# A change to a kernel

A Trainium2 kernel in raw Bass. Each change is traced through the code before it is run; then its result is given, and at the end why.

## The inputs

The reference program's inputs, by name, type and shape:

~~~text
L0_attn_x: float32 [16, 512, 256]
L0_attn_Wq: float32 [256, 256]
L0_attn_bq: float32 [256]
L0_attn_Wk: float32 [256, 256]
L0_attn_bk: float32 [256]
L0_attn_Wv: float32 [256, 256]
L0_attn_bv: float32 [256]
L0_attn_gamma: float32 [256]
L0_attn_beta: float32 [256]
L0_ffn_router_w: float32 [8, 256]
L0_ffn_experts_bias: float32 [8]
L0_ffn_w1: float32 [8, 256, 512]
L0_ffn_w3: float32 [8, 256, 512]
L0_ffn_w2: float32 [8, 512, 256]
L0_ffn_sw1: float32 [1, 256, 512]
L0_ffn_sw3: float32 [1, 256, 512]
L0_ffn_sw2: float32 [1, 512, 256]
~~~

## The kernel

This version passes the check below. Parts that the changes do not touch are left out, as marked.

~~~python
from contextlib import ExitStack
import concourse.bass as bass
from concourse import mybir
ALU = mybir.AluOpType
ACT = mybir.ActivationFunctionType
AX_X = mybir.AxisListType.X
F32 = mybir.dt.float32
R32 = mybir.dt.float32r
BF16 = mybir.dt.bfloat16
U32 = mybir.dt.uint32
I32 = mybir.dt.int32
P = 128
# ... lines 13 to 22 left out
def await_(engine, sem, count):
    if not isinstance(count, int) or count > 0:
        engine.wait_ge(sem, count)
# ... lines 26 to 30 left out
def weight_piece(q, raw, up, down):
    if q < 4:
        a, c = q // 2, q % 2
        n = up[0].shape[-1]
        return up[0][:, a, c], up[1][:, a, c], raw[:, a, n * c:n * (c + 1)]
# ... lines 36 to 39 left out
def chain(engine, sem, per_batch):
    at = [0, 0]
    def begin(batch):
        at[:] = [batch, 0]
    def mark(ins):
        at[1] += 1
        ins.then_inc(sem, 1)
    def link(ins):
        mark(ins)
        engine.wait_ge(sem, at[0] * per_batch + at[1])
# ... lines 50 to 56 stand in the diff
    NT = S // P
    NC = C // P
    HT = H // NC
    E = t["rw"].shape[0]
    NPAIR = len(PART_PAIRS)
    ROW_MASK = NPAIR * D
    ROWS_S = ROW_MASK + 1
    ROWS_ST = ROWS_S + 2
# ... lines 65 to 71 left out
    WHOLE, HALVES = routed_chunks(B * S, E, S)
    CHUNKS = WHOLE + HALVES
    STRIDE = region_rows(B * S, S)
    part_scr = nc.dram_tensor("part_scr", (2, 3, NC, P, S), BF16, kind="Internal").ap()
    mask_scr = nc.dram_tensor("mask_scr", (2, S), BF16, kind="Internal").ap()
    with ExitStack() as ctx:
# ... lines 78 to 81 left out
        def sem(name):
            return ctx.enter_context(nc.semaphore(name))
# ... lines 84 to 93 left out
        wv = [sb(f"wv_{s}", [P, NC, C + E], R32) for s in "hl"]
# ... lines 95 to 102 left out
        xhl = plan["high"][:]
# ... lines 104 to 116 left out
        NH = t["sw1"].shape[2] // P
        with nc.sbuf_tensor("sw_raw", [P, 3, NC * NH * P], F32) as sw_raw:
            pass
        with ExitStack() as lent:
            def lend(name, shape, dt=F32):
                return lent.enter_context(nc.sbuf_tensor(name, shape, dt))
            sw_hid = [lend(f"sw_hid_{k}", [P, NH, S], R32) for k in "hl"]
            sw_up = [lend("sw_up", [P, 2, NC, NH * P], R32), plan["low"]]
            sw_sil, sw_hf = lend("sw_sil", [P, 2, S]), lend("sw_hf", [P, 2, S])
            sw_down = [lend(f"sw_down_{k}", [P, NH, C], R32) for k in "hl"]
# ... lines 127 to 142 left out
        chunk_at_i, chunk_at = sb("chunk_at_i", [P, CHUNKS], I32), sb("chunk_at", [P, 3, CHUNKS])
        free = x_sb[:].rearrange("p t c -> p (t c)")
        after = free[:, 0:CHUNKS * (E - 1)].rearrange("p (r e) -> p r e", e=E - 1)
        chunk_f = free[:, 2 * C:2 * C + 6 * CHUNKS].rearrange("p (a r) -> p a r", r=CHUNKS)
# ... lines 147 to 156 left out
        (w_in, rows_in, consts, consts_dve, w_cut, rw_ps, rw_cut, setup_sem, bcol_ps, bcol_ok, pads, x_in,
         a_ready, sq_done, s1_ready, mk_ready, xt_ps, xh_done, xl_done, xn_stored, cleared,
         qk_ps, qf_ready, r1_done, b1_done, b2_done, v_ps, v_out, vaug_done, mk_out,
         mk_stored, s_scored, s_max, st_scored, exp_done, pv_done, ot_copied, o_ps, o_normed,
         y_stored, chain_ln, chain_small, chain_mask, mean_part, mean_ready, var_part, r0_ready, d1_ready, r1_ready, root_ready,
         rd_ready, mask_part, mask_sum, ones_ready, chain_rest, chain_norm, chain_quot, q_ready, normed,
         both_ready, ranks_ready, ranks_read, routes_ready, table_ready, chain_route, chain_table, filled, gate_differs, gate_grown) = [sem(n) for n in (
             "w_in rows_in consts consts_dve w_cut rw_ps rw_cut setup_sem bcol_ps bcol_ok pads x_in a_ready "
             "sq_done s1_ready mk_ready xt_ps xh_done xl_done xn_stored cleared qk_ps "
             "qf_ready r1_done b1_done b2_done v_ps v_out vaug_done mk_out mk_stored s_scored s_max "
             "st_scored exp_done pv_done ot_copied o_ps o_normed y_stored chain_ln chain_small chain_mask mean_part mean_ready var_part r0_ready d1_ready r1_ready root_ready "
# ... lines 168 to 175 stand in the diff
                "qk_written", "aug_loaded", "neg_high", "neg_low", "nm_ready", "neg_loaded", "row_in", "scattered"))
        AUG_DMAS = 2 * NPAIR + 2
        NEG_DMAS = 2 * QUARTERS
        s_units = []
        for half_ in range(2):
            for q in reversed(range(NT)):
                keys = P * (q + 1)
                heads = S // keys
# ... lines 184 to 218 left out
        TILE_ORDER = [t_ + NC * w for t_ in range(NC) for w in range(2)]
        AT_BEST = (1, 2, 3, 4, 6, 7)
        AT_RANK = 36
        AT_READ, AT_SLOT = 38, (4, 5)
        AT_BEST_LAST = (2, 3, 4, 5, 6, 7)
        AT_RANK_LAST = 10
        AT_READ_LAST, AT_SLOT_LAST = 11, (12, 13)
        AT_TABLE = (6, 7, 8, 9, 10, 11)
# ... lines 227 to 232 stand in the diff
        AT_SW_H, AT_SW_HL = (23, 26, 0, 1), (27, 28)
        AT_ONES = 25
        def group_at(i):
            return (i - 2) // GB if i >= 2 and (i - 2) % GB == 0 and i < B else None
        def scattered_in(i):
            if i >= B - 2:
                return {B - 2: [B - 5, B - 4, B - 3], B - 1: [B - 2, B - 1]}.get(i, [])
            return [i - 3] if i >= 3 else []
# ... lines 241 to 251 left out
        def _(sp):
            end_reg = ctx.enter_context(sp.register("end"))
            wst = qf[:].rearrange("p a (c n) -> p a c n", c=NC)
            def load_x(b):
                sp.dma_start(x_sb[:], t["x"][b].rearrange("(t p) c -> p t c", p=P)).then_inc(x_in, 16)
            load_x(0)
# ... lines 258 to 267 left out
            for a, (n, rows_) in enumerate((("sw1", C), ("sw3", C), ("sw2", 2 * C))):
                sp.dma_start(sw_raw[:, a].rearrange("p (c n) -> p c n", c=rows_ // P),
                             t[n][0].rearrange("(c p) n -> p c n", p=P)).then_inc(sw_in, 16)
            def store_norm(b):
                await_(sp, normed, b + 1)
                sp.dma_start(xn_dram[b].rearrange("(t p) c -> p t c", p=P), xn[:]).then_inc(xn_stored, 16)
            def fetch(b):
                await_(sp, scattered[b % 2], 16 * 2 * NT * (b // 2))
                await_(sp, xn_stored, 16 * (b + 1))
                sp.dma_start(xrow[:, b % 2], xn_dram[b].rearrange("(t p) c -> p t c", p=P)).then_inc(row_in[b % 2], 16)
            def fill_ends(experts):
                await_(sp, table_ready, 1)
                for e in experts:
                    sp.reg_load(end_reg, carry_i[0:1, e:e + 1])
                    end = sp.snap(end_reg)
                    sp.dma_start(expert_rows[bass.ds(end, S), :].rearrange("(t p) c -> p t c", p=P), zeros.to_broadcast([P, NT, C])
# ... lines 284 to 299 left out
            def load_early_rows():
                sp.dma_start(plan["raw"][:, 3 * 4 * C:].rearrange("p (t c) -> p t c", c=C),
                             xn_dram[1].rearrange("(t p) c -> p t c", p=P)).then_inc(plan["x_in"], 16)
# ... lines 303 to 307 left out
            def load_aug(b, par, tt):
                if b < 2:
                    await_(sp, pads, b + 1)
                if b == 1 and tt == 0:
                    await_(sp, sw_copied, 2)
# ... lines 313 to 329 left out
            def body(i, par, tail, attend, maxima, project, norm):
                if i == 0:
                    await_(sp, sw_copied, 2)
                    sp.dma_start(first_results[0].rearrange("(t p) c -> p t c", p=P), sw_out[:]).then_inc(sw_stored, 16)
                if i == 1:
                    await_(sp, sw_stored, 16)
# ... lines 336 to 345 left out
                if tail:
                    await_(sp, o_normed, GROUPS * i)
                    sp.dma_start(part_dram[i - 1].rearrange("(t p) c -> p t c", p=P), y[:]).then_inc(y_stored, 16)
                if project:
                    store_norm(i + 2)
                if norm and (not isinstance(i, int) or i + 4 < B):
                    await_(sp, a_ready, i + 4)
                    load_x(i + 4)
                if project:
# ... lines 355 to 357 left out
                if project:
                    if attend:
                        await_(sp, st_scored, NU * i + NU2)
                    load_aug(i + 2, par, 0)
                    store_parts(i + 2, 1)
                for b in scattered_in(i)[2:]:
                    fetch(b)
                if i == B - 2:
                    load_early()
# ... lines 367 to 372 stand in the diff
                    fill_ends(range(E))
            iterations(sp, body)
            await_(sp, xn_stored, 16 * B)
            await_(sp, y_stored, 16 * B)
        @block.gpsimd
        def _(pool):
            gp = nc.gpsimd
# ... lines 380 to 399 left out
            def scatter(b, tiles):
                await_(pool, routes_ready, b // GB + 1)
                await_(pool, row_in[b % 2], 16 * (b // 2 + 1))
                for n in tiles:
                    for k in range(2):
                        at = plan["slot"][:, k, NT * b + n:NT * b + n + 1]
                        gp.indirect_dma_start(expert_rows, bass.IndirectOffsetOnAxis(ap=at, axis=0), xrow[:, b % 2, n],
# ... lines 407 to 494 left out
            def shared_hid_low(m):
                await_(pool, sw_hh, m + 1)
                gp.tensor_tensor(sw_hid[1][:, m], sw_hf[:, m % 2], sw_hid[0][:, m].bitcast(F32), ALU.subtract
                                 ).then_inc(sw_hl_late, 1)
            def body(i, par, tail, attend, maxima, project, norm):
# ... lines 500 to 508 left out
                if project:
# ... lines 510 to 515 left out
                if project:
# ... lines 517 to 520 left out
                if project:
# ... lines 522 to 526 left out
                if project:
# ... lines 528 to 535 left out
                if i == -2:
                    for m in range(2, NH):
# ... lines 538 to 546 left out
        def _(act):
# ... lines 548 to 550 left out
                w = S - P * j
                await_(act, st_scored, NU * b + u + 1)
                if u == first_unit[g, j]:
                    await_(act, pv_done, NPV * b + PAIRS * (g - 1) + j // 2 + 1)
                fn(pT[j][:, h:h + heads], unit_view(column_bank(b, u), heads, w), ACT.Exp).then_inc(exp_done, 1)
            def copy_out(b, g):
                await_(act, pv_done, NPV * b + PAIRS * (g + 1))
                await_(act, o_ps, GROUPS * b + g - 1)
# ... lines 559 to 564 stand in the diff
                await_(act, bcol_ok, 1)
                await_(act, qk_ps, 2 * NC * b + k + 1)
                if k == 0:
                    await_(act, b2_done, 2 * NC * b)
                await_(act, qk_written[k // 2], 32 * b)
                scale = float(D) ** -0.5 if u < NC else 1.0
                fn(parts[:, 0, u], misc[K_BANK[k]][:], ACT.Relu, bias=bcol[:, u:u + 1], scale=scale)
                fn(qf[:, u], misc[K_BANK[k]][:], ACT.Relu, bias=bcol[:, u:u + 1], scale=scale).then_inc(qf_ready, 1)
# ... lines 573 to 582 left out
            def shared_high():
                await_(act, sw_in, 48)
                await_(act, rw_ps, 1)
                for q in range(SW_PIECES):
                    high, _, raw = sw_piece(q)
                    fn(high, raw, ACT.Copy).then_inc(sw_high, 1)
            def shared_silu(m):
                await_(act, sw_gu_ready, m + 1)
                if m >= 2:
                    await_(act, sw_h, m - 1)
                fn(sw_sil[:, m % 2], sw_gu[m % 2][0][:], ACT.Silu).then_inc(sw_silu, 1)
            def shared_out(h):
                await_(act, sw_y_ready, h + 1)
                fn(sw_out[:, 2 * h:2 * h + 2], sw_y, ACT.Copy).then_inc(sw_copied, 1)
            def shared_hid(m):
                await_(act, sw_h, m + 1)
# ... lines 599 to 604 stand in the diff
                await_(act, plan["w_in"], 48)
                fn(high, raw, ACT.Copy).then_inc(plan["w_high"], 1)
            def body(i, par, tail, attend, maxima, project, norm):
                for s in range(NU):
                    if attend:
                        exps(i, s)
                    if s == AT_COPY[3] and tail:
                        copy_out(i - 1, 3)
                    if i == -1 and s == 0:
                        for m in range(2, NH):
# ... lines 615 to 622 left out
                    if s in AT_X and project:
                        x_high(i + 2, AT_X.index(s))
                    if s in AT_K and project:
                        tile_out(i + 2, AT_K.index(s))
                    if s in AT_SECOND and project:
# ... lines 628 to 638 left out
                    if i == -2:
                        for m in range(NH):
# ... lines 641 to 656 left out
        def _(dve):
# ... lines 658 to 716 left out
            def shared_low(pieces):
                for q in pieces:
                    high, low, raw = sw_piece(q)
                    await_(dve, sw_high, q + 1)
                    vec.tensor_tensor(low, raw, high.bitcast(F32), ALU.subtract).then_inc(sw_low, 1)
            def shared_h(m):
                await_(dve, sw_silu, m + 1)
                if m >= 2:
                    await_(dve, sw_hl, m - 1)
                vec.tensor_tensor(sw_hf[:, m % 2], sw_sil[:, m % 2], sw_gu[m % 2][1][:], ALU.mult).then_inc(sw_h, 1)
            def shared_hid_low(m):
                await_(dve, sw_hh, m + 1)
                vec.tensor_tensor(sw_hid[1][:, m], sw_hf[:, m % 2], sw_hid[0][:, m].bitcast(F32), ALU.subtract
                                  ).then_inc(sw_hl, 1)
# ... lines 731 to 814 left out
            def x_low(b, c):
                await_(dve, xh_done, NC * b + c + 1)
                vec.tensor_tensor(xhl[:, 1, c], misc[1 - c][:], xhl[:, 0, c].bitcast(F32), ALU.subtract
                                  ).then_inc(xl_done, 1)
# ... lines 819 to 957 left out
            def table_lookup(at, kind, skip, dst):
                shape = [P, CHUNKS, E - 1]
                ends, skip = (r[:, 0:E - 1].rearrange("p (o e) -> p o e", o=1).to_broadcast(shape)
                              for r in (ends_at[:, kind], skip))
                at = at.rearrange("p (r o) -> p r o", o=1).to_broadcast(shape)
                table(vec.tensor_tensor(after, at, ends, ALU.is_ge))
                table(vec.tensor_reduce(chunk_f[:, dst], after, AX_X, ALU.add))
                table(vec.tensor_tensor(after, after, skip, ALU.mult))
                table(vec.tensor_reduce(chunk_f[:, dst + 1], after, AX_X, ALU.add))
# ... lines 967 to 1008 left out
            def body(i, par, tail, attend, maxima, project, norm):
                for s in range(NU):
# ... lines 1011 to 1021 left out
                    if project:
                        if i == -2 and s == 0:
                            for c in range(NC):
                                x_low(i + 2, c)
                        if i > -2 and s in AT_X_LOW:
                            x_low(i + 2, AT_X_LOW.index(s))
# ... lines 1028 to 1033 left out
                    if group_at(i) is not None:
                        pick_experts(group_at(i), s, AT_BEST if project else AT_BEST_LAST)
                        if s == (AT_READ if project else AT_READ_LAST):
                            group_ranks(group_at(i))
                        if not project and s in AT_SLOT_LAST:
# ... lines 1039 to 1107 left out
                    if i == -1:
                        for m in range(2, NH):
# ... lines 1110 to 1113 left out
        def _(pe):
# ... lines 1115 to 1128 left out
            def transposes(b, c):
                for i in range(NT):
                    last = tp(misc[1 - c][:, P * i:P * (i + 1)], xn[:, i, P * c:P * (c + 1)], identf[:])
                last.then_inc(xt_ps, 1)
            def project_tile(b, k):
                u = TILE_ORDER[k]
                for c in range(NC):
                    last = three(misc[K_BANK[k]][:], [w[:, c, u] for w in wqk], [xhl[:, a, c] for a in range(2)],
                                 c == 0, c == NC - 1)
                last.then_inc(qk_ps, 1)
            def values(b, q):
                for c in range(NC):
                    last = three(misc[V_BANK[q]][:, 0:C + E], [xhl[:, a, c, P * q:P * (q + 1)] for a in range(2)],
                                 [w[:, c] for w in wv], c == 0, c == NC - 1)
                last.then_inc(v_ps, 1)
            def shared_up(m):
                await_(pe, sw_low, 4)
                if m >= 2:
                    await_(pe, sw_h, m - 1)
                for a in range(2):
                    for c in range(NC):
                        last = three(sw_gu[m % 2][a][:], [sw_up[k][:, a, c, P * m:P * (m + 1)] for k in range(2)],
                                     [xhl[:, k, c] for k in range(2)], c == 0, c == NC - 1)
                last.then_inc(sw_gu_ready, 1)
            def shared_down(h):
                await_(pe, sw_low, SW_PIECES)
                await_(pe, sw_hl, 2)
                await_(pe, sw_hl_late, 2)
                await_(pe, sw_copied, h)
                for i in range(2):
                    q = 2 * h + i
                    for m in range(NH):
                        last = three(sw_y[:, i], [sw_hid[k][:, m, P * q:P * (q + 1)] for k in range(2)],
                                     [sw_down[k][:, m] for k in range(2)], m == 0, m == NH - 1)
                last.then_inc(sw_y_ready, 1)
            def row_scores(b, par, u):
                if b == 0 and u == 2:
                    await_(pe, sw_h, NH)
# ... lines 1167 to 1196 left out
            def weigh(b, par, g, pair):
                if (g, pair) == (0, 0):
                    await_(pe, vaug_done, b + 1)
                    if b == 0:
                        await_(pe, sw_copied, 2)
# ... lines 1202 to 1224 left out
            def body(i, par, tail, attend, maxima, project, norm):
                for s in range(NU):
# ... lines 1227 to 1233 left out
                    if project:
# ... lines 1235 to 1246 left out
                        if s == AT_K[0]:
                            await_(pe, xl_done, NC * (b + 1))
# ... lines 1249 to 1261 left out
                    if s == AT_ROWS[0] and attend:
                        if project:
                            await_(pe, qf_ready, 2 * NC * b + 3)
                        await_(pe, o_normed, GROUPS * i)
                        if group_at(i) is not None and not project:
                            await_(pe, ranks_read, group_at(i) + 1)
                        output_rows(i, 0)
                    if project:
# ... lines 1270 to 1276 left out
                    if s == AT_ROWS[1] and attend:
                        if project:
# ... lines 1279 to 1281 left out
                    if project:
# ... lines 1283 to 1289 left out
                    if s == AT_ROWS[2] and attend:
                        if project:
                            await_(pe, v_out, NT * b + 3)
                        output_rows(i, 2)
                    if group_at(i) is not None and project and s == AT_RANK:
# ... lines 1295 to 1297 left out
                    if group_at(i) is not None and not project and s == AT_RANK_LAST:
                        await_(pe, o_normed, GROUPS * i)
                        ranks(group_at(i))
                    if maxima:
                        row_scores(i + 1, 1 - par, s)
                    if tail and s == 1:
                        weigh(i - 1, 1 - par, GROUPS - 1, PAIRS - 1)
                    if attend:
                        column_scores(i, par, s)
                        for g in range(GROUPS):
                            for pair in range(PAIRS):
# ... lines 1309 to 1315 stand in the diff
    TILES = B * NT
    WHOLE, HALVES = routed_chunks(B * S, E, S)
    CHUNKS = WHOLE + HALVES
    STEPS = CHUNKS + B - 1
    assert CHUNKS % 2 == 1 and WHOLE == 2 * B and HALVES >= 2
    ACC, GOT = 4, 3
    COMPLETED, LATE = {3: (0, 1), 4: (2,), 5: (3,)}, 5
    TWICE = 20
    expert_results = nc.dram_tensor("expert_results", (WHOLE * S + HALVES * S // 2, C), F32, kind="Internal").ap()
    with ExitStack() as ctx:
# ... lines 1326 to 1329 left out
        def sem(name):
            return ctx.enter_context(nc.semaphore("f_" + name))
        acc = sb("acc", [P, ACC, NT, C])
        with ExitStack() as lent:
            lent_up = [lent.enter_context(nc.sbuf_tensor(f"even_up_{s}", [P, 2, NC, HID], R32))[:] for s in "hl"]
            lent_down = [lent.enter_context(nc.sbuf_tensor(f"even_dn_{s}", [P, NH, C], R32))[:] for s in "hl"]
# ... lines 1336 to 1338 left out
        w_up = [lent_up, [sb(f"w_up_{s}", [P, 2, NC, HID], R32)[:] for s in "hl"], early[1]]
        w_dn = [lent_down, [sb(f"w_dn_{s}", [P, NH, C], R32)[:] for s in "hl"], early[2]]
        SHARED = 2
        xr = plan["raw"][:, 3 * NC * HID:].rearrange("p (t c) -> p t c", c=C)
        xc = [sb(f"xc{i}", [P, 2, NC, S], R32) for i in range(2)]
        hid = [[sb(f"hid_{s}{i}", [P, NH, S], R32) for s in "hl"] for i in range(2)]
# ... lines 1345 to 1352 left out
        place = plan["place"]
        gu = [ps(f"gu{i}", [P, 2, 512]) for i in range(2)]
        yp = ps("yp", [P, NT, C])
        xt = ps("xt", [P, NC, S])
        outs = [sm2[:, k] for k in range(9)]
        out_y, out_sum, out_res, out_whole = (rows[:, k] for k in range(4))
        w_in = [plan["w_in"], sem("w_in")]
        w_high, w_low, xr_in = plan["w_high"], plan["w_low"], plan["x_in"]
        acc_in = [sem(f"acc_in{i}") for i in range(ACC)]
        gathered = [sem(f"gathered{i}") for i in range(GOT)]
# ... lines 1363 to 1373 stand in the diff
            return S // 2 if known(n) and WHOLE < n <= CHUNKS else S
        def piece(q, par):
            return weight_piece(q, w_raw[par], w_up[par], w_dn[par])
        def routed(engine, step, written_out=False):
            for n in range(1, 5):
                step(n, n % 2, (n + 1) // 2, 1 if n >= 3 else None)
            if written_out:
# ... lines 1381 to 1386 left out
            for n in range(WHOLE + 1, CHUNKS + 1):
                step(n, n % 2, None, B if n < WHOLE + 3 else None)
        def shared(step):
            for c in range(2, B):
                step(CHUNKS + c - 1, (CHUNKS + c - 1) % 2, c)
        block = ctx.enter_context(nc.Block())
        @block.sync
        def _(sp):
            expert_reg = ctx.enter_context(sp.register("expert"))
            row_reg = ctx.enter_context(sp.register("row"))
            def load_w(k, par, w1, w3, w2):
                if not known(k) or k >= 2:
                    sp.wait_ge(w_low, (k - 1) * PIECES)
                for a, (w, parts) in enumerate(((w1, NC), (w3, NC), (w2, NH))):
# ... lines 1401 to 1407 left out
            def chunk_rows(n):
                sp.reg_load(row_reg, plan["row"][0:1, bass.ds(n - 1, 1)])
                row = sp.snap(row_reg)
                return expert_rows[bass.ds(row, width(n)), :]
            def load_x(n, src):
                if not known(n) or n:
                    sp.wait_ge(xt_ps, NC * n)
                sp.dma_start(xr[:, 0:width(n) // P], src.rearrange("(t p) c -> p t c", p=P)).then_inc(xr_in, 16)
            def load_acc(c):
                sp.wait_ge(norm_stored, 16 * (c + 2))
                if c >= ACC:
                    sp.wait_ge(stored, 16 * (c - ACC + 1))
                sp.dma_start(acc[:, c % ACC], part_dram[c].rearrange("(t p) c -> p t c", p=P)
                             ).then_inc(acc_in[c % ACC], 16)
            def load_norm(pair):
                sp.wait_ge(norm_read, pair)
                for dst, src in ((out_y, part_dram), (out_sum, xn_dram)):
                    sp.dma_start(dst, src[pair - 1].rearrange("(t p) c -> p t c", p=P)).then_inc(norm_in, 16)
            def load_residual(pair):
                if known(pair) and pair == 1:
                    sp.dma_start(out_whole, first_results[0].rearrange("(t p) c -> p t c", p=P)).then_inc(result_in, 16)
                summed = known(pair) and pair == 2
                if summed:
                    sp.wait_ge(y_stored, 16)
                sp.dma_start(out_res, (first_results if summed else t["x"])[pair - 1].rearrange("(t p) c -> p t c", p=P)
                             ).then_inc(res_in, 16)
            def store_norm(pair):
                sp.wait_ge(norm_read, pair + 1)
                sp.dma_start(part_dram[pair - 1].rearrange("(t p) c -> p t c", p=P), out_whole
                             ).then_inc(norm_stored, 16)
            def store_result(n):
                sp.wait_ge(y_out, n + 1)
                if known(n) and n == 0:
                    sp.dma_start(first_results[1].rearrange("(t p) c -> p t c", p=P), yo[:]).then_inc(y_stored, 16)
# ... lines 1442 to 1447 left out
                sp.dma_start(out[c].rearrange("(t p) c -> p t c", p=P), acc[:, c % ACC]).then_inc(stored, 16)
            def store_half(h):
                sp.wait_ge(final_done, B + h)
                t_ = slice(NT // 2 * h, NT // 2 * (h + 1))
                sp.dma_start(out[B - 1].rearrange("(t p) c -> p t c", p=P)[:, t_], acc[:, (B - 1) % ACC, t_]
                             ).then_inc(stored, 16)
            def routed_step(n, par, begins, ends):
# ... lines 1455 to 1463 stand in the diff
                    load_norm(begins)
                if not early and (not known(n) or n < CHUNKS - 1):
                    load_routed(n + 2, par)
                if par == 1 and begins is not None:
                    load_residual(begins)
                if par == 0 and ends is not None:
                    store_norm(ends)
            def shared_step(n, par, c):
                if c == 2:
# ... lines 1473 to 1480 stand in the diff
                if c > LATE:
                    for k in COMPLETED.get(LATE, ()) if c == LATE + 1 else ():
                        store_out(k)
                        load_acc(k + ACC)
                    store_out(c - 2)
                    if c - 2 + ACC < B:
                        load_acc(c - 2 + ACC)
            sp.sem_inc(norm_read, 1)
            sp.sem_inc(norm_stored, 16)
            load_x(1, chunk_rows(1))
# ... lines 1491 to 1494 left out
            load_x(2, chunk_rows(2))
# ... lines 1496 to 1503 left out
        def _(pool):
# ... lines 1505 to 1508 left out
            def cut_low(k, par, pieces=range(PIECES)):
                if known(k) and k > CHUNKS:
# ... lines 1511 to 1513 left out
                    pool.wait_ge(w_high, k * PIECES + (q + 1))
                    gp.tensor_tensor(low, raw, high.bitcast(F32), ALU.subtract).then_inc(w_low, 1)
            def gather(c, i):
                if c >= GOT:
                    pool.wait_ge(final_done, c - GOT + 1)
                for k in range(2):
                    at = place[:, k, NT * c + i:NT * c + i + 1]
# ... lines 1521 to 1529 stand in the diff
                pool.wait_ge(norm_in, 32 * pair)
                gp.tensor_tensor(out_sum, out_sum, out_y, ALU.add).then_inc(sum_ready, 1)
            def norm_beta(pair):
                pool.wait_ge(res_in, 16 * pair)
                if known(pair) and pair == 1:
                    pool.wait_ge(result_in, 16)
                    gp.tensor_tensor(out_res, out_res, out_whole, ALU.add).then_inc(result_added, 1)
                    pool.wait_ge(result_added, 1)
# ... lines 1538 to 1556 left out
            def norm_end(pair):
                pool.wait_ge(y_scaled, pair)
                pool.wait_ge(res_ready, pair)
                pool.wait_ge(norm_stored, 16 * pair)
# ... lines 1561 to 1564 left out
                cut_low(n + 1, 1 - par, (0, 1))
                if par == 1 and ends is not None:
                    norm_end(ends)
                if par == 0 and begins is not None:
                    norm_root(begins)
                cut_low(n + 1, 1 - par, range(2, PIECES))
                if par == 0 and begins is not None:
                    norm_beta(begins)
# ... lines 1573 to 1578 stand in the diff
        def _(act):
            fn = nc.scalar.activation
            def cut_high(k, half, pieces):
                if known(k) and k > CHUNKS:
                    return
                for q in pieces:
                    high, _, raw = piece(q, half)
                    if q == 0:
                        act.wait_ge(w_in[half], 24 * (k - half) + 48)
                    fn(high, raw, ACT.Copy).then_inc(w_high, 1)
            def tile(n, par, m):
                act.wait_ge(gu_ready, NH * n + m + 1)
                w = width(n)
                fn(sil[:, m % 2, 0:w], gu[m % 2][:, 0, 0:w], ACT.Silu).then_inc(silu_done, 1)
# ... lines 1593 to 1598 stand in the diff
            def first_step():
                tile(0, 0, 0)
                x_high(1, 1)
                for m in range(1, NH):
                    tile(0, 0, m)
                    cut_high(1, 1, (2 * m - 2, 2 * m - 1))
            def routed_step(n, par, begins, ends):
                if width(n) < S:
                    cut_high(n + 1, 1 - par, (0, 1))
                    tile(n, par, 0)
                    x_high(n + 1, 1 - par)
# ... lines 1610 to 1620 left out
                x_high(n + 1, 1 - par)
# ... lines 1622 to 1625 left out
                    norm_squares(begins)
                if not known(n) or n > 1:
                    copy_result(n - 1)
                tile(n, par, 1)
                cut_high(n + 1, 1 - par, (2, 3))
                tile(n, par, 2)
                act.wait_ge(y_ready, n)
                cut_high(n + 1, 1 - par, (4, 5))
# ... lines 1634 to 1641 stand in the diff
                    tile(n, par, m)
            def norm_squares(pair):
                act.wait_ge(row_sums, pair)
                fn(outs[1], outs[0], ACT.Copy, scale=-1.0 / C).then_inc(mean_ready, 1)
                act.wait_ge(mean_ready, pair)
                for i in range(NT):
                    last = fn(junk[:, i], out_sum[:, i], ACT.Square, bias=sm2[:, 1, i:i + 1],
                              accum_out=vs[:, i:i + 1])
# ... lines 1650 to 1660 left out
            x_high(0, 0)
# ... lines 1662 to 1665 left out
        def _(dve):
            vec = nc.vector
            def tile(n, par, m):
                if not known(n) or NH * n + m >= 2:
                    dve.wait_ge(hl_done, NH * n + (m - 1))
                dve.wait_ge(silu_done, NH * n + m + 1)
                w = width(n)
                vec.tensor_tensor(hf[:, m % 2, 0:w], sil[:, m % 2, 0:w], gu[m % 2][:, 1, 0:w], ALU.mult
                                  ).then_inc(h_done, 1)
                dve.wait_ge(hh_done, NH * n + m + 1)
# ... lines 1676 to 1681 stand in the diff
                    vec.tensor_tensor(xc[par][:, 1, c, 0:w], xt[:, c, 0:w], xc[par][:, 0, c, 0:w].bitcast(F32),
                                      ALU.subtract).then_inc(xl_done, 1)
            def add_shared(c):
                dve.wait_ge(y_ready, CHUNKS + c)
                dve.wait_ge(acc_in[c % ACC], 16 * (c // ACC + 1))
                at = acc[:, c % ACC]
                vec.tensor_tensor(at, yp[:], at, ALU.add).then_inc(y_out, 1)
            def norm_centre(pair):
# ... lines 1690 to 1701 left out
            def first_step():
                tile(0, 0, 0)
                x_low(1, 1)
                for m in range(1, NH):
                    tile(0, 0, m)
            def routed_step(n, par, begins, ends):
                tile(n, par, 0)
                x_low(n + 1, 1 - par)
                if known(n) and n == 1:
# ... lines 1711 to 1713 left out
                for m in range(1, NH):
                    tile(n, par, m)
            def complete(c, k):
                if k == 0:
                    dve.wait_ge(gathered[c % GOT], 16 * 2 * NT * (c // GOT + 1))
                    if 1 < c < B - 1:
                        dve.wait_ge(y_out, CHUNKS + c)
# ... lines 1721 to 1727 left out
                                                    gate[:, 3 + k, NT * c + i:NT * c + i + 1], at,
                                                    ALU.mult, ALU.add)
                last.then_inc(final_done if k and c < B - 1 else final_chain, 1)
            def add_half(h):
                dve.wait_ge(final_chain, B + 1)
                dve.wait_ge(y_ready, STEPS + h)
                t_ = slice(NT // 2 * h, NT // 2 * (h + 1))
                at = acc[:, (B - 1) % ACC, t_]
# ... lines 1736 to 1743 stand in the diff
                if c >= 3:
                    add_shared(c - 1)
                if c == B - 1:
                    complete(B - 2, 0)
                for m in range(1, NH):
                    tile(n, par, m)
                for b in COMPLETED.get(c, ()):
                    for k in range(2):
                        complete(b, k)
            x_low(0, 0)
            first_step()
            routed(dve, routed_step)
            shared(shared_step)
            complete(B - 2, 1)
            for k in range(2):
                complete(B - 1, k)
            for h in range(2):
                add_half(h)
        @block.tensor
        def _(pe):
# ... lines 1764 to 1769 stand in the diff
                for c in range(NC):
                    for i in range(width(n) // P):
                        last = tp(xt[:, c, P * i:P * (i + 1)], xr[:, i, P * c:P * (c + 1)], ident[:])
                    last.then_inc(xt_ps, 1)
            def up(n, m, par, wpar):
                if not known(n) or NH * n + m >= 2:
                    pe.wait_ge(h_done, NH * n + (m - 1))
                for a in range(2):
                    k = 0
                    for c in range(NC):
                        for x, y in PRODUCTS:
                            last = mm(gu[m % 2][:, a, 0:width(n)], w_up[wpar][x][:, a, c, P * m:P * (m + 1)],
                                      xc[par][:, y, c, 0:width(n)], start=k == 0, stop=k == 3 * NC - 1)
                            k += 1
                last.then_inc(gu_ready, 1)
            def down(n, par, wpar):
                pe.wait_ge(hl_done, NH * (n + 1))
                if not known(n) or n:
                    pe.wait_ge(y_out, n)
                for i in range(width(n) // P):
                    j = 0
                    for m in range(NH):
                        for x, y in PRODUCTS:
                            last = mm(yp[:, i], hid[par][x][:, m, P * i:P * (i + 1)], w_dn[wpar][y][:, m],
                                      start=j == 0, stop=j == 3 * NH - 1)
                            j += 1
                    if known(n) and n == STEPS - 1 and i == NT // 2 - 1:
                        last.then_inc(y_ready, 1)
                last.then_inc(y_ready, 1)
            def routed_step(n, par, begins, ends):
                wpar = SHARED if known(n) and n == 0 else par
                pe.wait_ge(w_low, PIECES * n + 4)
# ... lines 1802 to 1822 stand in the diff
            routed(pe, routed_step, written_out=True)
            shared(shared_step)
            down(STEPS - 1, (STEPS - 1) % 2, SHARED)
def program(nc, t, out):
    B, S, C = t["x"].shape
    E, NT = t["rw"].shape[0], S // P
    part_dram = nc.dram_tensor("attention_sum", (B, S, C), F32, kind="Internal").ap()
    xn_dram = nc.dram_tensor("layernorm_rows", (B, S, C), F32, kind="Internal").ap()
# ... lines 1831 to 1836 stand in the diff
          nc.sbuf_tensor("slot_f", [P, 2, B * NT], F32) as slot_f, nc.sbuf_tensor("turns", [P, 4, E], F32) as turns,
          nc.sbuf_tensor("chunk_row", [P, chunks], I32) as chunk_row,
          nc.sbuf_tensor("gate", [P, 5, B * NT], F32) as gate, nc.sbuf_tensor("place", [P, 2, B * NT], U32) as place, nc.sbuf_tensor("ident", [P, P], F32) as ident, nc.sbuf_tensor("early_raw", [P, 4 * 4 * C], F32) as early_raw,
          nc.sbuf_tensor("early_high", [P, 2, C // P, S], R32) as early_high,
          nc.sbuf_tensor("early_low", [P, 2, C // P, 2 * C], R32) as early_low,
          nc.sbuf_tensor("early_down", [P, 2, NT * C], R32) as early_down,
          nc.semaphore("early_w_in") as w_in, nc.semaphore("early_w_high") as w_high,
          nc.semaphore("early_w_low") as w_low, nc.semaphore("early_x_in") as x_in):
# ... lines 1845 to 1852 stand in the diff
        "w2": "L0_ffn_w2", "sw1": "L0_ffn_sw1", "sw3": "L0_ffn_sw3", "sw2": "L0_ffn_sw2"}
def kernel(**inputs):
    import numpy as _np
    import concourse.bacc as _bacc
    from concourse import mybir as _mybir
    from concourse.bass_utils import run_bass_kernel_spmd as _run
    nc = _bacc.Bacc("TRN2", target_bir_lowering=False, num_devices=1)
    arrays, args = {}, {}
    for short, name in _INS.items():
        a = _np.ascontiguousarray(inputs[name])
        arrays[f"in_{name}_dram"] = a
        args[short] = nc.dram_tensor(f"in_{name}_dram", a.shape, _mybir.dt.from_np(a.dtype), kind="ExternalInput").ap()
    out = nc.dram_tensor("out_0_dram", args["x"].shape, F32, kind="ExternalOutput").ap()
# ... lines 1866 to 1868 left out
~~~

## The check

Each version is built for the chip and then run in the instruction-level simulator with its race detector on. The run must end, and the outputs must be finite and agree with the reference within bounds. A version can fail by a data race, a semaphore race, a deadlock, NaN or inf, wrong values, a read of memory that it has not written, or a refusal by the build. The simulator fills memory that was never written with NaN and refuses most reads of bytes that still belong to an earlier tile.

## Change 1, to the kernel above

~~~diff
--- before.py
+++ after.py
@@ -50,7 +50,7 @@
     def end():
         assert at[1] == per_batch, tuple(at)
     return begin, mark, link, end
-def attention_phase(nc, t, part_dram, xn_dram, expert_rows, first_results, plan):
+def attention_phase(nc, t, part_dram, xn_dram, expert_rows, first_results, split_rows, plan):
     B, S, C = t["x"].shape
     H = 16
     D = C // H
@@ -168,8 +168,8 @@
              "rd_ready mask_part mask_sum ones_ready chain_rest chain_norm chain_quot "
              "q_ready normed both_ready ranks_ready ranks_read routes_ready table_ready chain_route chain_table "
              "filled gate_differs gate_grown").split()]
-        (sw_in, sw_high, sw_low, sw_gu_ready, sw_silu, sw_h, sw_hh, sw_hl, sw_hl_late, sw_y_ready, sw_copied, sw_stored) = [
-            sem(n) for n in ("sw_in sw_high sw_low sw_gu_ready sw_silu sw_h sw_hh sw_hl sw_hl_late sw_y_ready sw_copied "
+        (sw_in, sw_high, sw_low, sw_gu_ready, sw_silu, sw_h, sw_hh, sw_hl, sw_hl_late, sw_y_ready, split_stored, sw_copied, sw_stored) = [
+            sem(n) for n in ("sw_in sw_high sw_low sw_gu_ready sw_silu sw_h sw_hh sw_hl sw_hl_late sw_y_ready split_stored sw_copied "
                              "sw_stored").split()]
         qk_written, aug_loaded, neg_high, neg_low, nm_ready, neg_loaded, row_in, scattered = (
             [sem(f"{n}{i}") for i in range(2)] for n in (
@@ -227,6 +227,7 @@
         AT_GATE_IN, AT_GATE_EXP, AT_GATE = 12, 24, 32
         AT_PLACES = (13, 21, 22, 30, 31)
         AT_HIGH = (33, 35, 36, 38, 40, 42)
+        FIRST_SPLIT = 2
         AT_SW_UP, AT_SW_DOWN, AT_SW_OUT = (18, 19, 36, 38), (10, 14), (12, 18)
         AT_SW_LOW = (34, 11, 22)
         AT_SW_SILU, AT_SW_HH = (21, 21, 36, 38), (22, 23)
@@ -367,6 +368,9 @@
                     load_early_rows()
                 if maxima:
                     load_neg(i + 1, 1 - par, 0)
+                if project and i + 2 >= FIRST_SPLIT:
+                    await_(sp, xl_done, NC * (i + 3))
+                    sp.dma_start(split_rows[i + 2].bitcast(F32), xhl.bitcast(F32)).then_inc(split_stored, 16)
                 for b in scattered_in(i + 1)[:2]:
                     fetch(b)
                 if i == B - 1:
@@ -559,6 +563,7 @@
                 fn(oTs[:, g % 2], oT[:], ACT.Copy).then_inc(ot_copied, 1)
             def x_high(b, c):
                 await_(act, xt_ps, NC * b + c + 1)
+                await_(act, split_stored, 16 * (b - FIRST_SPLIT))
                 fn(xhl[:, 0, c], misc[1 - c][:], ACT.Copy).then_inc(xh_done, 1)
             def tile_out(b, k):
                 u = TILE_ORDER[k]
@@ -599,6 +604,7 @@
                 fn(sw_hid[0][:, m], sw_hf[:, m % 2], ACT.Copy).then_inc(sw_hh, 1)
             def early_high(q):
                 high, _, raw = weight_piece(q, *early_weights(plan, C))
+                await_(act, split_stored, 16 * (B - FIRST_SPLIT))
                 await_(act, v_ps, NT * B)
                 await_(act, xl_done, NC * B)
                 await_(act, qk_ps, 2 * NC * B)
@@ -1309,7 +1315,7 @@
                                 if last_unit[g, 2 * pair + 1] + 2 == s:
                                     weigh(i, par, g, pair)
             iterations(pe, body)
-def ffn_phase(nc, t, part_dram, xn_dram, expert_rows, first_results, plan, out):
+def ffn_phase(nc, t, part_dram, xn_dram, expert_rows, first_results, split_rows, plan, out):
     B, S, C = t["x"].shape
     E, _, HID = t["w1"].shape
     NT, NC, NH = S // P, C // P, HID // P
@@ -1363,11 +1369,11 @@
         (xt_ps, xh_done, xl_done, gu_ready, silu_done, h_done, hh_done, hl_done, y_ready, y_out,
          y_stored, stored, first_in, consts, final_chain, final_done, params_in, norm_in, res_in,
          sum_ready, res_ready, row_sums, mean_ready, centred, vs_done, out_chain, y_scaled, norm_read,
-         norm_stored, result_in, result_added) = [sem(n) for n in (
+         norm_stored, result_in, result_added, split_in) = [sem(n) for n in (
              "xt_ps xh_done xl_done gu_ready silu_done h_done hh_done hl_done y_ready y_out "
              "y_stored stored first_in consts final_chain final_done params_in norm_in res_in "
              "sum_ready res_ready row_sums mean_ready centred vs_done out_chain y_scaled norm_read "
-             "norm_stored result_in result_added").split()]
+             "norm_stored result_in result_added split_in").split()]
         def known(v):
             return isinstance(v, int)
         def width(n):
@@ -1455,9 +1461,7 @@
                 early = width(n) < S and n < CHUNKS - 1
                 if early:
                     load_routed(n + 2, par)
-                if known(n) and n >= CHUNKS - 1:
-                    load_x(n + 2, xn_dram[n + 3 - CHUNKS])
-                else:
+                if not known(n) or n < CHUNKS - 1:
                     load_x(n + 2, chunk_rows(n + 2))
                 store_result(n - 1)
                 if par == 1 and begins is not None:
@@ -1473,8 +1477,6 @@
                     store_result(CHUNKS)
                     for k in range(ACC):
                         load_acc(k)
-                if c < B - 2:
-                    load_x(n + 2, xn_dram[c + 2])
                 for k in COMPLETED.get(c - 1, ()) if c <= LATE else ():
                     store_out(k)
                     load_acc(k + ACC)
@@ -1521,9 +1523,16 @@
                     gp.indirect_dma_start(got[:, c % GOT, k, i], None, expert_results,
                                           bass.IndirectOffsetOnAxis(ap=at, axis=0)
                                           ).then_inc(gathered[c % GOT], 16)
+            def load_split(n):
+                pool.wait_ge(gu_ready, NH * (n - 1))
+                gp.dma_start(xc[n % 2][:], split_rows[n - CHUNKS + 1]).then_inc(split_in, 16)
             def gathers():
+                ahead = 2
                 for p in range(B * NT):
                     after = p // 2 if p < TWICE else p - TWICE // 2
+                    if after >= NH * ahead - 6 and CHUNKS + ahead + 1 < STEPS:
+                        load_split(CHUNKS + ahead + 1)
+                        ahead += 1
                     pool.wait_ge(h_done, NH * (CHUNKS + 1) + NH - 1 + after)
                     gather(p // NT, p % NT)
             def norm_sum(pair):
@@ -1573,6 +1582,8 @@
             cut_low(1, 1)
             pool.wait_ge(params_in, 32)
             routed(pool, step)
+            load_split(CHUNKS + 1)
+            load_split(CHUNKS + 2)
             pool.wait_ge(y_stored, 16 * (CHUNKS + 1))
             gathers()
         @block.scalar
@@ -1593,6 +1604,8 @@
                 act.wait_ge(h_done, NH * n + m + 1)
                 fn(hid[par][0][:, m, 0:w], hf[:, m % 2, 0:w], ACT.Copy).then_inc(hh_done, 1)
             def x_high(n, par):
+                if known(n) and n > CHUNKS:
+                    return
                 for c in range(NC):
                     act.wait_ge(xt_ps, NC * n + c + 1)
                     fn(xc[par][:, 0, c, 0:width(n)], xt[:, c, 0:width(n)], ACT.Copy).then_inc(xh_done, 1)
@@ -1634,8 +1647,6 @@
                 tile(n, par, 3)
             def shared_step(n, par, c):
                 tile(n, par, 0)
-                if c < B - 1:
-                    x_high(n + 1, 1 - par)
                 if c == 2:
                     copy_result(CHUNKS)
                 for m in range(1, NH):
@@ -1676,6 +1687,8 @@
                 vec.tensor_tensor(hid[par][1][:, m, 0:w], hf[:, m % 2, 0:w], hid[par][0][:, m, 0:w].bitcast(F32),
                                   ALU.subtract).then_inc(hl_done, 1)
             def x_low(n, par):
+                if known(n) and n > CHUNKS:
+                    return
                 for c in range(NC):
                     dve.wait_ge(xh_done, NC * n + c + 1)
                     w = width(n)
@@ -1736,8 +1749,6 @@
                 vec.tensor_tensor(at, yp[:, t_], at, ALU.add).then_inc(final_done, 1)
             def shared_step(n, par, c):
                 tile(n, par, 0)
-                if c < B - 1:
-                    x_low(n + 1, 1 - par)
                 if c > LATE:
                     for k in range(2):
                         complete(c - 2, k)
@@ -1764,6 +1775,8 @@
             mm, tp = nc.tensor.matmul, nc.tensor.transpose
             PRODUCTS = ((0, 0), (0, 1), (1, 0))
             def transposes(n):
+                if known(n) and n > CHUNKS:
+                    return
                 pe.wait_ge(xr_in, 16 * (n + 1))
                 if not known(n) or n:
                     pe.wait_ge(xl_done, NC * n)
@@ -1802,21 +1815,19 @@
                 pe.wait_ge(xl_done, NC * (n + 1))
                 up(n, 0, par, wpar)
                 transposes(n + 1)
-                up(n, 1, par, wpar)
                 if not known(n) or n:
                     pe.wait_ge(w_low, PIECES * n)
                     down(n - 1, 1 - par, SHARED if known(n) and n == 1 else 1 - par)
-                for m in range(2, NH):
+                for m in range(1, NH):
                     up(n, m, par, wpar)
             def shared_step(n, par, c):
-                pe.wait_ge(xl_done, NC * (n + 1))
-                up(n, 0, par, SHARED)
-                if c < B - 1:
-                    transposes(n + 1)
+                pe.wait_ge(split_in, 16 * (c - 1))
+                for m in range(2):
+                    up(n, m, par, SHARED)
                 if c == 2:
                     pe.wait_ge(w_low, PIECES * (CHUNKS + 1))
                 down(n - 1, 1 - par, SHARED if c > 2 else 1 - par)
-                for m in range(1, NH):
+                for m in range(2, NH):
                     up(n, m, par, SHARED)
             transposes(0)
             routed_step(0, 0, None, None)
@@ -1831,6 +1842,7 @@
     rows = E * region_rows(B * S, S)
     expert_rows = nc.dram_tensor("expert_rows", (rows, C), F32, kind="Internal").ap()
     first_results = nc.dram_tensor("first_results", (2, S, C), F32, kind="Internal").ap()
+    split_rows = nc.dram_tensor("split_rows", (B, P, 2, C // P, S), R32, kind="Internal").ap()
     chunks = sum(routed_chunks(B * S, E, S))
     with (nc.sbuf_tensor("slot", [P, 2, B * NT], U32) as slot, nc.sbuf_tensor("best", [P, 2, B * NT], F32) as best,
           nc.sbuf_tensor("chunk_expert", [P, chunks], I32) as chunk_expert,
@@ -1845,8 +1857,8 @@
         plan = {"slot": slot, "best": best, "expert": chunk_expert, "row": chunk_row, "slot_f": slot_f,
                 "turns": turns, "gate": gate, "place": place, "ident": ident, "raw": early_raw, "high": early_high, "low": early_low, "down": early_down,
                 "w_in": w_in, "w_high": w_high, "w_low": w_low, "x_in": x_in}
-        attention_phase(nc, t, part_dram, xn_dram, expert_rows, first_results, plan)
-        ffn_phase(nc, t, part_dram, xn_dram, expert_rows, first_results, plan, out)
+        attention_phase(nc, t, part_dram, xn_dram, expert_rows, first_results, split_rows, plan)
+        ffn_phase(nc, t, part_dram, xn_dram, expert_rows, first_results, split_rows, plan, out)
 _INS = {"x": "L0_attn_x", "wq": "L0_attn_Wq", "bq": "L0_attn_bq", "wk": "L0_attn_Wk", "bk": "L0_attn_bk",
         "wv": "L0_attn_Wv", "bv": "L0_attn_bv", "gamma": "L0_attn_gamma", "beta": "L0_attn_beta",
         "rw": "L0_ffn_router_w", "rb": "L0_ffn_experts_bias", "w1": "L0_ffn_w1", "w3": "L0_ffn_w3",
~~~

### Trace

1. The hunks in order.
   - `attention_phase` gains `split_rows`, and there is a new semaphore `split_stored`.
   - `FIRST_SPLIT = 2`. SP stores `xhl` to `split_rows[i + 2]`.
   - ACT `x_high` and `early_high` wait on `split_stored`.
   - `ffn_phase` gains `split_rows` and the semaphore `split_in`.
   - SP drops `load_x` for the steps above `CHUNKS`.
   - Pool gains `load_split`: two calls before the gathers and the rest inside `gathers`.
   - `x_high`, `x_low` and `transposes` return for `n > CHUNKS`, and their calls in the shared steps go.
   - PE `routed_step` puts `down(n - 1)` before `up(n, 1)`. PE `shared_step` waits on `split_in` and puts `down` after `up(n, 1)`.
   - `split_rows` becomes a DRAM tensor (B, P, 2, C//P, S) of R32, passed to both phases.

2. Names and operands. The 13 names on the left of the `sw_` tuple match the 13 strings, `split_stored` standing between `sw_y_ready` and `sw_copied` in both. `split_in` is last in both of its lists. `early_high` is `[P, 2, C // P, S]`, the shape of `split_rows[b]` and of `xc[i]`. The SP store bitcasts both sides to F32, so it is a plain copy. The Pool load is R32 to R32; the Trainium skill's DMA page says a float32r destination always casts and that a cast belongs to GpSimd's queue. Pool issues it, so it is allowed. No on-chip buffer grows.

3. Can `x_high` overwrite `xhl` while its store reads it? The store of batch b happens in body i = b-2, after `await_(sp, xl_done, NC * (i + 3))`, when all lows of batch b are written. For b=2 `x_high` needs count 0. For b=3 it needs 16, the store of batch 2. For b=B-1 it needs 16*(B-3). `x_low` follows `xh_done`, so it is covered too. PE only reads `xhl`, which does not conflict with the store. Batch b+1's store cannot start until `x_high(b + 1)` has seen batch b's store land, so `split_stored` never has two DMAs adding at once. That suspicion closes.

4. Can the early weights overwrite `plan["high"]` under the last store? Stores cover b = 2..B-1, which is B-2 of them, and `early_high` waits 16*(B - 2). SP reaches the last in body B-3, so the wait can be met. It also gives the DRAM write a completion that ACT has seen before `w_high`, which Pool follows in `cut_low`. The bytes of `split_rows` are therefore in place before `load_split`.

5. Indices in the second phase. Shared step c has n = CHUNKS + c - 1, and `load_split(n)` reads `split_rows[n - CHUNKS + 1]`, which is c. For c=2, n=CHUNKS+1 reads row 2, the first stored. `ahead` runs from 2 while `CHUNKS + ahead + 1 < STEPS`, so the last load can be step CHUNKS+B-2 = STEPS-1, the last shared step.

6. Counts of the cut `load_x`, `transposes` and `x_*`. Loads now end at step CHUNKS (`n < CHUNKS - 1` loads n+2). `transposes(CHUNKS)` waits `xr_in` 16*(CHUNKS+1), fed by loads 0..CHUNKS. `routed_step(CHUNKS)` waits `xl_done` NC*(CHUNKS+1), which is reached. Its calls for CHUNKS+1 return on all three engines alike.

7. PE order. In routed steps `down(n - 1)` needs `hl_done` NH*n, `y_out` n-1 and `w_low` PIECES*n. The first is step n-1's tiles; the last is already implied by the entry wait PIECES*n+4. `copy_result(n - 1)` on ACT, before `tile(n, par, 1)`, is met sooner than before. In shared steps `up(n, 1)` needs only `h_done` NH*n, and DVE's `add_shared(c - 1)` follows its tile 0, while `up(n, 2)` needs `h_done` NH*n+1 from that tile 0. No cycle appears.

8. Does a Pool wait in `gathers` close a cycle? Take NH=4 as an illustration. At ahead=2 the load falls at after=2 (p=4) and waits `gu_ready` NH*(CHUNKS+2), all `up`s of step c=2. These need no gather, since DVE's first `complete` here is at the end of c=3. At ahead=3 it falls at after=6 (p=12) and waits for step c=3's `up`s, which precede that step's `complete`. Gathers 0..7 were issued already if NT=4. The pattern holds on later trips; no deadlock is found.

9. Overwriting `xc`. `load_split(n)` waits `gu_ready` NH*(n-1), so all `up`s of step n-2, the last readers of `xc[n % 2]`, are complete. For n=CHUNKS+1 that is step CHUNKS-1. The DVE read of that high half ended before those `up`s, through `xl_done`. The buffer is safe to write.

10. Does PE know that its load has landed? The increments are `.then_inc(split_in, 16)`, one semaphore for both parities. The wait is `pe.wait_ge(split_in, 16 * (c - 1))`. Run it: load A (n=CHUNKS+1) issues once step CHUNKS-1's `up`s end. Load B (n=CHUNKS+2) issues after `gu_ready` NH*(CHUNKS+1), step CHUNKS's `up`s. Step CHUNKS reads the other `xc` and never waits on `split_in`, and Pool does not wait for A between the two calls. So A and B may both be in flight when PE waits for 16.

11. Could queue order save it? The Trainium skill's DMA page says all 16 engines post +1 independently on this path, that DMAs on one queue are not ordered in completion, and that two in-flight DMAs sharing a semaphore let the wait for the first pass on increments of the second. Fifteen increments of A and one of B meet 16 while an engine's share of A is missing. No line closes this.

12. A middle trip: load n=CHUNKS+3 waits `gu_ready` NH*(CHUNKS+2), which implies A landed because step c=2 waited for 16. It says nothing of B, so step c=3's wait for 32 can be met by a mix of B and the third load. The same overlap repeats on every later load. By contrast `row_in`, `scattered`, `acc_in` and `gathered` are split by slot, and `load_x` waits `xt_ps`, after PE has waited for the preceding load on `xr_in`.

13. Weighing. Stores, indices, counts, order and operands hold. The shared `split_in` remains: its wait for 16 can be met by increments of two unordered loads, and this follows from the program's ordering on every run, whatever the timing. The incomplete `xc` read that could follow is a consequence of that wait. The forecast is a semaphore race reported at `split_in`.

Verdict before the run: it fails with a semaphore race (chance of passing: 12 in 100).

### Result

The version failed with a semaphore race.

~~~text
SemaphoreRace: Pool (I-18107) increments semaphore 241:f_split_in from 16 to 32 and is not ordered after PE (I-24673)'s wait for it >= 16, which can be met by Pool (I-18105) (incremented it to 16) and also by this update: on hardware the wait may pass after either.
~~~

## Trying a fix

Step 10 found this fault. Semaphore 241 is `f_split_in`: Pool I-18105 is the first load, raising it to 16, and I-18107 the second, raising it to 32, unordered after PE I-24673's wait for 16. Each `xc` slot needs its own count; serialising the loads would lose the prefetch.

~~~diff
--- before.py
+++ after.py
@@ -1370,9 +1370,10 @@
          y_stored, stored, first_in, consts, final_chain, final_done, params_in, norm_in, res_in,
          sum_ready, res_ready, row_sums, mean_ready, centred, vs_done, out_chain, y_scaled, norm_read,
-         norm_stored, result_in, result_added, split_in) = [sem(n) for n in (
+         norm_stored, result_in, result_added) = [sem(n) for n in (
              "xt_ps xh_done xl_done gu_ready silu_done h_done hh_done hl_done y_ready y_out "
              "y_stored stored first_in consts final_chain final_done params_in norm_in res_in "
              "sum_ready res_ready row_sums mean_ready centred vs_done out_chain y_scaled norm_read "
-             "norm_stored result_in result_added split_in").split()]
+             "norm_stored result_in result_added").split()]
+        split_in = [sem(f"split_in{i}") for i in range(2)]
         def known(v):
             return isinstance(v, int)
@@ -1526,5 +1527,5 @@
             def load_split(n):
                 pool.wait_ge(gu_ready, NH * (n - 1))
-                gp.dma_start(xc[n % 2][:], split_rows[n - CHUNKS + 1]).then_inc(split_in, 16)
+                gp.dma_start(xc[n % 2][:], split_rows[n - CHUNKS + 1]).then_inc(split_in[n % 2], 16)
             def gathers():
                 ahead = 2
@@ -1822,5 +1823,5 @@
                     up(n, m, par, wpar)
             def shared_step(n, par, c):
-                pe.wait_ge(split_in, 16 * (c - 1))
+                pe.wait_ge(split_in[par], 16 * (c // 2))
                 for m in range(2):
                     up(n, m, par, SHARED)
~~~

Shared steps 2 and 3 each wait for 16 on their own slot, steps 4 and 5 for 32, matching the loads. The next load of a slot waits for `gu_ready` after the step that waited for the previous one, so no foreign increment can meet a wait. One semaphore more is needed, which should fit. The main risk is a memory race in left-out lines that the first fault hid; a pass is more likely than not. Chance of passing: 84 in 100.

The patched version passed the check.

The pass confirms that separate counters for the two `xc` slots, with thresholds 16, 16, 32, 32 and so on, end the race, and that the extra semaphore fits. It shows nothing of a chip, where the patched version was not run. The patch cures the fault and gives up neither the two loads ahead nor any part of the change. The text before the run is too strong in "Each `xc` slot needs its own count" and in "would lose the prefetch". By the rule, one semaphore would also do if Pool waited in `load_split` for the full count of the earlier loads before it issued the next one. Each load could still be issued ahead of the step that reads it, and only the overlap of two loads in flight would be given up. That form was not run.

## Why change 1 failed

Where DMA loads raise one semaphore, an increment that a wait does not count is safe only if it is ordered after that wait or after the increments that the wait counted; the message applies this rule. Before the change, `load_x(n)` waited for `xt_ps` at NC*n, which PE reached only after its `xr_in` wait for the preceding load. A chip can be harmed: PE could read `xc` before it is complete. This kernel on a chip: not run.

The trace in hindsight. Steps 10 and 11 decided it. Step 12 is false in "which implies A landed because step c=2 waited for 16": by step 11's own count, fifteen increments of A and one of B meet 16, so that wait does not show that A landed. The conclusion there stands, as the wait for 32 is mixed too. Step 8's deadlock check used NH=4 and NT=4 as an illustration. The patched version keeps the stores, the loads, the gather order and the PE order unchanged, so its pass also settles those doubts in the simulator.

To carry over. When DMA loads are issued ahead into two alternating buffers, check that each load's increment is ordered after the consumer's wait for the previous load on the same semaphore, or after that load's own completion; a wait that only frees the target buffer, as `gu_ready` does here, does not give that order while both buffers share one semaphore.
